# A change to a kernel

A Trainium2 kernel in Tile for eight cores. Each change is traced through the code before it is run; then its result is given, and at the end why.

## The inputs

From the reference program:

~~~python
kernel_name = 'mk_early_fusion_d1_tok_img512_r4_4e34ba'
~~~

The reference program's inputs, by name, type and shape, before any split over the cores:

~~~text
x: bfloat16 [8, 518, 518, 3]
txt: bfloat16 [8, 77, 128]
L0_tok_conv_w: bfloat16 [16, 16, 15, 128]
L0_tok_conv_b: bfloat16 [128]
L0_tok_gamma: bfloat16 [128]
L0_tok_beta: bfloat16 [128]
L0_tok_dense_w: bfloat16 [128, 128]
L0_tok_dense_b: bfloat16 [128]
L0_attn_W_in: bfloat16 [128, 1536]
L0_attn_b_in: bfloat16 [1536]
L0_attn_W_out: bfloat16 [512, 128]
L0_attn_b_out: bfloat16 [128]
L0_ffn_pos_w: bfloat16 [128, 1, 3]
L0_ffn_pos_b: bfloat16 [128]
L0_ffn_qkv_w: bfloat16 [384, 128]
L0_ffn_qkv_b: bfloat16 [384]
L0_ffn_wo_w: bfloat16 [128, 128]
L0_ffn_wo_b: bfloat16 [128]
~~~

## The kernel

This version passes the check below.

~~~python
import concourse.tile as tile
from concourse import mybir
F32 = mybir.dt.float32
BF = mybir.dt.bfloat16
Op = mybir.AluOpType
AF = mybir.ActivationFunctionType
T = 1101
NT = 9
G = 9
BIG = 64.0
def input_shard_spec():
    return {
        "x": (("core_a", "core_b", "hbm"), None, None, None),
        "txt": (("core_a", "core_b", "hbm"), None, None),
    }
def kernel(tc, ins, outs):
    nc = tc.nc
    V, S, P, TE = nc.vector, nc.scalar, nc.gpsimd, nc.tensor
    out = outs[0]
    def nt(i):
        return 128 if i < 8 else T - 1024
    with tc.sbuf_pool(name="const", bufs=1) as cp:
        ident = cp.tile([128, 128], BF, name="ident")
        V.memset(ident[:], 1.0)
        P.affine_select(out=ident[:], in_=ident[:], compare_op=Op.is_equal, fill=0.0, base=0, pattern=[[-1, 128]], channel_multiplier=1)
        identB = cp.tile([128, 128], BF, name="identB")
        V.tensor_scalar(out=identB[:], in0=ident[:], scalar1=BIG, scalar2=None, op0=Op.mult)
        identC = cp.tile([128, 128], BF, name="identC")
        V.tensor_scalar(out=identC[:], in0=ident[:], scalar1=2 * BIG, scalar2=None, op0=Op.mult)
        tri = cp.tile([128, 128], BF, name="tri")
        V.memset(tri[:], 0.0)
        P.affine_select(out=tri[:], in_=tri[:], compare_op=Op.is_ge, fill=-30000.0, base=0, pattern=[[1, 128]], channel_multiplier=-1)
        ones_r = cp.tile([1, 128], BF, name="ones_r")
        V.memset(ones_r[:], 1.0)
        onesd = cp.tile([128, 1], BF, name="onesd")
        V.memset(onesd[:], 1.0 / 128)
        cent = cp.tile([128, 128], BF, name="cent")
        V.tensor_scalar(out=cent[:], in0=ident[:], scalar1=-1.0 / 128, scalar2=None, op0=Op.add)
        neghalf = cp.tile([128, 16], F32, name="neghalf")
        V.memset(neghalf[:], -0.5)
        biasA = cp.tile([128, 1], F32, name="biasA")
        V.memset(biasA[:], -BIG)
        biasC = cp.tile([128, 1], F32, name="biasC")
        V.memset(biasC[:], -2 * BIG)
        h2c = cp.tile([128, NT, 128], F32, name="h2c")
        x2T = cp.tile([128, 1112], BF, name="x2T")
        V.memset(x2T[:], 0.0)
        mine = cp.tile([128, NT, 128], BF, name="mine")
        V.memset(mine[:, 8, :], 0.0)
        win = cp.tile([128, 3, 8, 64], BF, name="win")
        for s in range(3):
            nc.scalar.dma_start(out=win[:, s], in_=ins["L0_attn_W_in"][:, :].rearrange("p (a s c) -> p s a c", s=3, c=64)[:, s])
        wout = cp.tile([128, 4, 128], BF, name="wout")
        nc.scalar.dma_start(out=wout[:], in_=ins["L0_attn_W_out"][:, :].rearrange("(j p) c -> p j c", p=128))
        bin4 = cp.tile([4, 3, 2, 64], BF, name="bin4")
        for s in range(3):
            nc.scalar.dma_start(out=bin4[:, s], in_=ins["L0_attn_b_in"][:].rearrange("(p a s d) -> p s a d", p=4, a=2, s=3)[:, s])
        bout = cp.tile([1, 128], BF, name="bout")
        nc.scalar.dma_start(out=bout[:], in_=ins["L0_attn_b_out"][:].unsqueeze(0))
        wd = cp.tile([128, 128], BF, name="wd")
        nc.scalar.dma_start(out=wd[:], in_=ins["L0_tok_dense_w"][:, :])
        rows = cp.tile([8, 128], BF, name="rows")
        vecs = ["L0_tok_conv_b", "L0_tok_gamma", "L0_tok_beta", "L0_ffn_pos_b"]
        for k, nme in enumerate(vecs):
            nc.scalar.dma_start(out=rows[k : k + 1, :], in_=ins[nme][:].unsqueeze(0))
        bd = cp.tile([1, 128], BF, name="bd")
        nc.scalar.dma_start(out=bd[:], in_=ins["L0_tok_dense_b"][:].unsqueeze(0))
        fqkv = cp.tile([128, 3, 128], BF, name="fqkv")
        nc.scalar.dma_start(out=fqkv[:], in_=ins["L0_ffn_qkv_w"][:, :].rearrange("(s o) c -> o s c", s=3))
        fb = cp.tile([1, 3, 128], BF, name="fb")
        nc.scalar.dma_start(out=fb[:].rearrange("p a b -> p (a b)"), in_=ins["L0_ffn_qkv_b"][:].unsqueeze(0))
        wo = cp.tile([128, 128], BF, name="wo")
        nc.scalar.dma_start(out=wo[:], in_=ins["L0_ffn_wo_w"][:, :])
        wob = cp.tile([1, 128], BF, name="wob")
        nc.scalar.dma_start(out=wob[:], in_=ins["L0_ffn_wo_b"][:].unsqueeze(0))
        pw = cp.tile([128, 3], BF, name="pw")
        nc.scalar.dma_start(out=pw[:], in_=ins["L0_ffn_pos_w"][:, :, :].rearrange("c a k -> c (a k)"))
        txt = cp.tile([77, 128], BF, name="txt")
        nc.scalar.dma_start(out=txt[:], in_=ins["txt"][0, :, :])
        colv = cp.tile([128, 4], F32, name="colv")
        colb = cp.tile([128, 4], BF, name="colb")
        c0b = cp.tile([128, 128], F32, name="c0b")
        c1b = cp.tile([128, 128], F32, name="c1b")
        c2b = cp.tile([128, 128], F32, name="c2b")
        Ac = cp.tile([128, 128], BF, name="Ac")
        qb = cp.tile([128, 3, 4], F32, name="qb")
        qbv = cp.tile([128, 4], BF, name="qbv")
        wp = cp.tile([128, 3, 2, 2, 4, 32], BF, name="wp")
        V.memset(wp[:], 0.0)
        wv = cp.tile([128, 3, 128], BF, name="wv")
        wT = cp.tile([128, 3, 128], BF, name="wT")
        woT = cp.tile([128, 128], BF, name="woT")
        qkb = cp.tile([128, 2, 2], F32, name="qkb")
        bvo = cp.tile([128, 1], BF, name="bvo")
        pwf = cp.tile([128, 3], F32, name="pwf")
        pwq = cp.tile([128, 3], F32, name="pwq")
        fbp = cp.tile([1, 2, 2, 4, 32], BF, name="fbp")
        V.memset(fbp[:], 0.0)
        wpu = cp.tile([128, 2, 2, 4, 32], BF, name="wpu")
        V.memset(wpu[:], 0.0)
        with tc.psum_pool(name="psA", bufs=2) as pa:
            def small(shape, dt=F32):
                return pa.tile(shape, dt, name="s", tag="s")
            p_ = small([128, 8], BF)
            TE.transpose(p_[:, 0:4], rows[0:4, :], ident[0:4, 0:4])
            V.tensor_copy(out=colv[:], in_=p_[:, 0:4])
            V.tensor_copy(out=colb[:], in_=p_[:, 0:4])
            A_ = cp.tile([128, 128], BF, name="A_")
            V.tensor_scalar(out=A_[:], in0=wd[:], scalar1=colv[:, 1:2], scalar2=None, op0=Op.mult)
            p_ = small([128, 128])
            TE.matmul(p_[:], lhsT=cent[:], rhs=A_[:], start=True, stop=True)
            V.tensor_copy(out=Ac[:], in_=p_[:])
            p_ = small([128, 128])
            TE.matmul(p_[:], lhsT=colb[:, 2:3].to_broadcast([128, 128]), rhs=wd[:], start=True, stop=False)
            TE.matmul(p_[:], lhsT=ones_r[:], rhs=bd[:], start=False, stop=True)
            V.tensor_copy(out=c0b[:], in_=p_[:])
            p_ = small([128, 3, 4], BF)
            for s in range(3):
                TE.transpose(p_[:, s, :], bin4[:, s].rearrange('p a d -> p (a d)'), ident[0:4, 0:4])
            V.tensor_copy(out=qb[:], in_=p_[:])
            V.tensor_copy(out=qbv[:], in_=p_[:, 2, :])
            p_ = small([128, 128])
            for j in range(4):
                TE.matmul(p_[:], lhsT=qbv[:, j : j + 1].to_broadcast([128, 128]), rhs=wout[:, j, :], start=(j == 0), stop=False)
            TE.matmul(p_[:], lhsT=ones_r[:], rhs=bout[:], start=False, stop=True)
            V.tensor_copy(out=c1b[:], in_=p_[:])
            p_ = small([128, 4, 128], BF)
            for s in range(3):
                TE.transpose(p_[:, s, :], fqkv[:, s, :], ident[:])
            TE.transpose(p_[:, 3, :], wo[:], ident[:])
            V.tensor_copy(out=wT[:], in_=p_[:, 0:3, :])
            V.tensor_copy(out=woT[:], in_=p_[:, 3, :])
            V.tensor_copy(out=pwf[:], in_=pw[:])
            V.tensor_scalar(out=pwf[:, 1:2], in0=pwf[:, 1:2], scalar1=1.0, scalar2=None, op0=Op.add)
            sc = 128.0 ** -0.5
            V.tensor_scalar(out=pwq[:], in0=pwf[:], scalar1=sc, scalar2=None, op0=Op.mult)
            for k in range(3):
                V.tensor_scalar(out=wv[:, k, :], in0=wT[:, 2, :], scalar1=pwf[:, k : k + 1], scalar2=None, op0=Op.mult)
                for qk in range(2):
                    V.tensor_scalar(
                        out=wp[:, k, qk].rearrange("p g h s -> p (g h) s")[:, :, 0:16],
                        in0=wT[:, qk, :].rearrange("p (h d) -> p h d", d=16),
                        scalar1=(pwq if qk == 0 else pwf)[:, k : k + 1], scalar2=None, op0=Op.mult)
            for qk in range(2):
                V.tensor_copy(out=wpu[:, qk].rearrange("p g h s -> p (g h) s")[:, :, 0:16], in_=wT[:, qk, :].rearrange("p (h d) -> p h d", d=16))
                V.tensor_copy(out=fbp[:, qk].rearrange("p g h s -> p (g h) s")[:, :, 0:16], in_=fb[:, qk, :].rearrange("p (h d) -> p h d", d=16))
            p_ = small([128, 5])
            for qk in range(2):
                for g in range(2):
                    o = p_[:, qk * 2 + g : qk * 2 + g + 1]
                    TE.matmul(o, lhsT=wpu[:, qk, g].rearrange("p h s -> p (h s)"), rhs=colb[:, 3:4], start=True, stop=False)
                    TE.matmul(o, lhsT=fbp[:, qk, g].rearrange("p h s -> p (h s)"), rhs=ones_r[:, 0:1], start=False, stop=True)
            TE.matmul(p_[:, 4:5], lhsT=wT[:, 2, :], rhs=colb[:, 3:4], start=True, stop=False)
            TE.matmul(p_[:, 4:5], lhsT=fb[:, 2, :], rhs=ones_r[:, 0:1], start=False, stop=True)
            V.tensor_scalar(out=qkb[:, 0, :], in0=p_[:, 0:2], scalar1=sc, scalar2=None, op0=Op.mult)
            V.tensor_copy(out=qkb[:, 1, :], in_=p_[:, 2:4])
            V.tensor_copy(out=bvo[:], in_=p_[:, 4:5])
            p_ = small([128, 128])
            TE.matmul(p_[:], lhsT=bvo[:].to_broadcast([128, 128]), rhs=woT[:], start=True, stop=False)
            TE.matmul(p_[:], lhsT=ones_r[:], rhs=wob[:], start=False, stop=True)
            V.tensor_copy(out=c2b[:], in_=p_[:])
            with tc.sbuf_pool(name="act1", bufs=1) as ap, tc.sbuf_pool(name="wk1", bufs=3) as wk:
                h = ap.tile([128, NT, 128], F32, name="h")
                r1 = ap.tile([128, NT, 128], F32, name="r1")
                with tc.sbuf_pool(name="conv", bufs=1) as vp, tc.sbuf_pool(name="convx", bufs=2) as xp:
                    ws = []
                    cw = ins["L0_tok_conv_w"]
                    for s in range(5):
                        w_ = vp.tile([54, 18, 128], BF, name=f"ws{s}")
                        (P if s % 2 else V).memset(w_[:], 0.0)
                        off, u0 = ((1, 1), (0, 1), (2, 1), (1, 0), (1, 2))[s]
                        for c in range(3):
                            (nc.sync, nc.gpsimd)[c % 2].dma_start(
                                out=w_[off * 3 + c : off * 3 + c + 46 : 3, u0 : u0 + 16, :],
                                in_=cw[:, :, s * 3 + c, :].rearrange("u v d -> v u d"))
                        ws.append(w_)
                    weff = vp.tile([54, 18, 128], BF, name="weff")
                    for lo, n in ((0, 12), (12, 6)):
                        pb = pa.tile([128, 12, 128], F32, name="big", tag="big")
                        for u in range(0, n, 4):
                            m = min(4, n - u)
                            for s in range(5):
                                TE.matmul(pb[0:54, u : u + m, :], lhsT=ident[0:54, 0:54], rhs=ws[s][:, lo + u : lo + u + m, :], start=(s == 0), stop=(s == 4))
                        S.copy(out=weff[:, lo : lo + n, :], in_=pb[0:54, 0:n, :])
                    XT = vp.tile([54, 32, 514], BF, name="XT")
                    V.memset(XT[:, :, 0:1], 0.0)
                    x = ins["x"]
                    for r in range(4):
                        xt = xp.tile([128, 1544], BF, name="xt")
                        V.memset(xt[:, 0:4], 0.0)
                        nc.sync.dma_start(out=xt[:, 3:1542], in_=x[0, r * 128 : (r + 1) * 128, 0:513, :].rearrange("h w c -> h (w c)"))
                        for g in range(4):
                            pt = small([54, 8, 128], BF)
                            for k in range(8):
                                b = 48 * (g * 8 + k)
                                TE.transpose(pt[:, k, :], xt[:, b : b + 54], ident[:])
                            (V.tensor_copy if g % 2 else S.copy)(out=XT[:, g * 8 : g * 8 + 8, 1 + r * 128 : 129 + r * 128], in_=pt[:])
                    xr = vp.tile([1, 1544], BF, name="xr")
                    V.memset(xr[:, 0:4], 0.0)
                    nc.sync.dma_start(out=xr[:, 3:1542], in_=x[0, 512:513, 0:513, :].rearrange("h w c -> h (w c)"))
                    pt = small([54, 32])
                    for k in range(32):
                        TE.matmul(pt[:, k : k + 1], lhsT=xr[:, 48 * k : 48 * k + 54], rhs=ones_r[:, 0:1], start=True, stop=True)
                    V.tensor_copy(out=XT[:, :, 513:514], in_=pt[:].unsqueeze(2))
                    yT = vp.tile([128, 1024], BF, name="yT")
                    sq = vp.tile([128, 1024], BF, name="sq")
                    for hf in range(2):
                        py = small([128, 512])
                        for u in range(18):
                            r0 = hf * 256 + u
                            rhs = XT[:, :, r0 : r0 + 241 : 16].rearrange("p w r -> p r w")
                            TE.matmul(py[:], lhsT=weff[:, u, :], rhs=rhs, start=(u == 0), stop=(u == 17))
                        S.activation(out=yT[:, hf * 512 : hf * 512 + 512], in_=py[:], func=AF.Identity, bias=colv[:, 0:1])
                        pc = small([128, 512])
                        TE.matmul(pc[:], lhsT=cent[:], rhs=yT[:, hf * 512 : hf * 512 + 512], start=True, stop=True)
                        S.activation(out=sq[:, hf * 512 : hf * 512 + 512], in_=pc[:], func=AF.Square)
                    pv = small([128, 8])
                    for i in range(8):
                        TE.matmul(pv[:, i : i + 1], lhsT=sq[:, i * 128 : i * 128 + 128], rhs=onesd[:], start=True, stop=True)
                    rs = vp.tile([128, 8], F32, name="rs")
                    V.tensor_scalar(out=rs[:], in0=pv[:], scalar1=1e-3, scalar2=None, op0=Op.add)
                    P.tensor_tensor(out=rs[:], in0=rs[:], in1=neghalf[:, 0:8], op=Op.pow)
                    for i in range(8):
                        ph = small([128, 128])
                        TE.matmul(ph[:], lhsT=yT[:, i * 128 : i * 128 + 128], rhs=Ac[:], start=True, stop=True)
                        V.scalar_tensor_tensor(out=h[:, i, :], in0=ph[:], scalar=rs[:, i : i + 1], in1=c0b[:], op0=Op.mult, op1=Op.add)
                    V.tensor_copy(out=h[0:77, 8, :], in_=txt[:])
                x1T = ap.tile([128, NT * 128], BF, name="x1T")
                V.memset(x1T[:, T:], 0.0)
                QT = ap.tile([128, 4, NT * 128], BF, name="QT")
                KT = ap.tile([128, 4, NT * 128], BF, name="KT")
                V1 = ap.tile([128, NT, 8, 65], BF, name="V1")
                V.memset(V1[:, :, :, 64:65], 1.0)
                def ln(src, n, dst):
                    st = wk.tile([128, 6], F32, name="st")
                    mv = wk.tile([128, 2], F32, name="mv")
                    rr = wk.tile([128, 1], F32, name="rr")
                    V.bn_stats(st[:n], src)
                    V.bn_aggr(mv[:n], st[:n])
                    V.tensor_scalar(out=rr[:n], in0=mv[:n, 1:2], scalar1=1e-5, scalar2=None, op0=Op.add)
                    P.tensor_tensor(out=rr[:n], in0=rr[:n], in1=neghalf[:n, 0:1], op=Op.pow)
                    V.tensor_scalar(out=dst, in0=src, scalar1=mv[:n, 0:1], scalar2=rr[:n, 0:1], op0=Op.subtract, op1=Op.mult)
                for i in range(NT):
                    n = nt(i)
                    x1 = wk.tile([128, 128], BF, name="x1")
                    ln(h[:n, i, :], n, x1[:n])
                    pt = small([128, 128], BF)
                    TE.transpose(pt[:, :n], x1[:n, :], ident[:n, :n])
                    V.tensor_copy(out=x1T[:, i * 128 : i * 128 + n], in_=pt[:, :n])
                    P.tensor_tensor(out=r1[:n, i, :], in0=h[:n, i, :], in1=x1[:n], op=Op.add)
                    P.tensor_tensor(out=r1[:n, i, :], in0=r1[:n, i, :], in1=c1b[:n], op=Op.add)
                for j in range(4):
                    for s, dst in ((0, QT), (1, KT)):
                        pb = pa.tile([128, 1536], F32, name="big", tag="big")
                        for c, n in ((0, 512), (512, 512), (1024, 128)):
                            TE.matmul(pb[:, c : c + n], lhsT=win[:, s, 2 * j : 2 * j + 2, :].rearrange('p a d -> p (a d)'), rhs=x1T[:, c : c + n], start=True, stop=True)
                        if s == 0:
                            S.activation(out=dst[:, j, :], in_=pb[:, 0:1152], func=AF.Identity, bias=qb[:, s, j : j + 1])
                        else:
                            V.tensor_scalar(out=dst[:, j, :], in0=pb[:, 0:1152], scalar1=qb[:, s, j : j + 1], scalar2=None, op0=Op.add)
                for i in range(NT):
                    n = nt(i)
                    pv = small([128, 8, 64])
                    TE.matmul(pv[:n], lhsT=x1T[:, i * 128 : i * 128 + n], rhs=win[:, 2], start=True, stop=True)
                    (V.tensor_copy if i % 2 else S.copy)(out=V1[:n, i, :, 0:64], in_=pv[:n])
                for i in range(NT):
                    n = nt(i)
                    hp = (8, 4, 4, 2, 2, 2, 1, 1, 1)[i]
                    on = wk.tile([128, 8, 64], BF, name="on")
                    for hg in range(2):
                        po = small([128, 4, 65])
                        m = min(hp, 4)
                        for h0 in range(0, 4, m):
                            pb = pa.tile([128, 12, 128], F32, name="big", tag="big")
                            for hh in range(m):
                                j, a = h0 + hh, hg
                                for kt in range(i + 1):
                                    o = pb[:, hh * (i + 1) + kt, 0:n]
                                    TE.matmul(o, lhsT=KT[64 * a : 64 * a + 64, j, kt * 128 : kt * 128 + 128], rhs=QT[64 * a : 64 * a + 64, j, i * 128 : i * 128 + n], start=True, stop=(kt < i))
                                    if kt == i:
                                        TE.matmul(o, lhsT=ident[:], rhs=tri[:, 0:n], start=False, stop=True)
                            nb = m * (i + 1)
                            pe = wk.tile([128, 12, 128], BF, name="pe")
                            S.activation(out=pe[:, 0:nb, 0:n], in_=pb[:, 0:nb, 0:n], func=AF.Exp, scale=0.125)
                            for hh in range(m):
                                hd = 2 * (h0 + hh) + hg
                                for kt in range(i + 1):
                                    kn = nt(kt)
                                    TE.matmul(po[:n, h0 + hh, :], lhsT=pe[:kn, hh * (i + 1) + kt, 0:n], rhs=V1[:kn, kt, hd, :], start=(kt == 0), stop=(kt == i))
                        rc = wk.tile([128, 4, 1], F32, name="rc")
                        V.reciprocal(out=rc[:n], in_=po[:n, :, 64:65])
                        V.tensor_tensor(out=on[:n].rearrange('p (j a) d -> p a j d', a=2)[:, hg], in0=po[:n, :, 0:64], in1=rc[:n].to_broadcast([n, 4, 64]), op=Op.mult)
                    pt = small([128, 4, 128], BF)
                    for j in range(4):
                        TE.transpose(pt[:, j, :n], on[:n, 2 * j : 2 * j + 2, :].rearrange('p a d -> p (a d)'), ident[:n, :n])
                    oT = wk.tile([128, 4, 128], BF, name="oT")
                    V.tensor_copy(out=oT[:, :, :n], in_=pt[:, :, :n])
                    pw_ = small([128, 128])
                    for j in range(4):
                        TE.matmul(pw_[:n], lhsT=oT[:, j, :n], rhs=wout[:, j, :], start=(j == 0), stop=(j == 3))
                    h2 = wk.tile([128, 128], F32, name="h2")
                    V.tensor_tensor(out=h2[:n], in0=pw_[:n], in1=r1[:n, i, :], op=Op.add)
                    P.tensor_tensor(out=h2c[:n, i, :], in0=h2[:n], in1=c2b[:n], op=Op.add)
                    x2 = wk.tile([128, 128], BF, name="x2")
                    ln(h2[:n], n, x2[:n])
                    pt = small([128, 128], BF)
                    TE.transpose(pt[:, :n], x2[:n, :], ident[:n, :n])
                    V.tensor_copy(out=x2T[:, 1 + i * 128 : 1 + i * 128 + n], in_=pt[:, :n])
            QT2 = cp.tile([128, 8, 1104], BF, name="QT2")
            P.memset(QT2[:], 0.0)
            KT2 = cp.tile([128, 2, G, 123], BF, name="KT2")
            V2 = cp.tile([128, G, 8, 17], BF, name="V2")
            V.memset(V2[:, :, :, 16:17], 1.0)
            for g in range(2):
                pb = pa.tile([128, 1536], F32, name="big", tag="big")
                for c, n in ((0, 512), (512, 512), (1024, 77)):
                    for k in range(3):
                        TE.matmul(pb[:, c : c + n], lhsT=wp[:, k, 0, g].rearrange("p h s -> p (h s)"), rhs=x2T[:, c + k : c + k + n], start=(k == 0), stop=(k == 2))
                for hh in range(4):
                    sl = slice(32 * hh, 32 * hh + 16)
                    if hh % 2:
                        S.activation(out=QT2[sl, g * 4 + hh, 0:T], in_=pb[sl, 0:T], func=AF.Identity, bias=qkb[sl, 0, g : g + 1])
                    else:
                        V.tensor_scalar(out=QT2[sl, g * 4 + hh, 0:T], in0=pb[sl, 0:T], scalar1=qkb[sl, 0, g : g + 1], scalar2=None, op0=Op.add)
                pb = pa.tile([128, 3, 512], F32, name="big", tag="big")
                for c in range(G):
                    for k in range(3):
                        TE.matmul(pb[:, c // 3, (c % 3) * 123 : (c % 3) * 123 + 123], lhsT=wp[:, k, 1, g].rearrange("p h s -> p (h s)"),
                                  rhs=x2T[:, c + k : c + k + 9 * 122 + 1 : 9], start=(k == 0), stop=(k == 2))
                V.tensor_scalar(out=KT2[:, g].rearrange("p (a b) e -> p a (b e)", a=3), in0=pb[:, :, 0:369], scalar1=qkb[:, 1, g : g + 1], scalar2=None, op0=Op.add)
            for c in range(G):
                pv = small([128, 8, 16])
                for k in range(3):
                    TE.matmul(pv[:123], lhsT=x2T[:, c + k : c + k + 9 * 122 + 1 : 9], rhs=wv[:, k, :], start=(k == 0), stop=(k == 2))
                (V.tensor_copy if c % 2 else S.copy)(out=V2[:123, c, :, 0:16], in_=pv[:123])
        with tc.psum_pool(name="psB", bufs=1) as pbp, tc.sbuf_pool(name="wk2", bufs=3) as wk:
            nk = [123 if c < 3 else 122 for c in range(G)]
            units = [(i, hd) for i in range(NT) for hd in range(8)]
            U = len(units)
            Ls, l9s, cds, tbs, nbs, Ms, tps, PTs, paccs, vas, tp9s, PT9s = ({} for _ in range(12))
            def qs_(u):
                i, hd = units[u]
                return QT2[:, hd, i * 128 : i * 128 + nt(i)]
            def fill(u, b):
                L = Ls[u, b] = pbp.tile([128, 492], F32, name=f"L{b}", tag=f"L{b}", bufs=2)
                i, hd = units[u]
                TE.matmul(L[: nt(i), :], lhsT=qs_(u), rhs=KT2[:, hd // 4, 4 * b : 4 * b + 4, :], start=True, stop=True)
            def fill9(u):
                i, hd = units[u]
                l9 = l9s[u // 4] = pbp.tile([128, 4, 128], F32, name="l9", tag="l9", bufs=1)
                for k in range(4):
                    TE.matmul(l9[: nt(i), k, 0:123], lhsT=qs_(u + k), rhs=KT2[:, hd // 4, 8, :], start=True, stop=True)
            def cmax(u, c):
                i, hd = units[u]
                n = nt(i)
                if u not in cds:
                    cds[u] = wk.tile([128, G, 8], F32, name="cd")
                if c < 8:
                    V.max(cds[u][:n, c, :], Ls[u, c // 4][:n, (c % 4) * 123 : (c % 4) * 123 + nk[c]])
                else:
                    V.max(cds[u][:n, 8, :], l9s[u // 4][:n, hd % 4, 0 : nk[8]])
            def merge(u, step):
                i, hd = units[u]
                n = nt(i)
                cf = cds[u][:n].rearrange("p a b -> p (a b)")
                if step == 0:
                    if hd == 0:
                        tbs[i] = wk.tile([128, 8, 8], F32, name="tb")
                        vas[i] = wk.tile([128, 8, 8], F32, name="va")
                    V.max(vas[i][:n, hd], cf)
                elif step == 1:
                    V.match_replace(cf, vas[i][:n, hd], cf, -3.0e38)
                elif step == 2:
                    V.max(tbs[i][:n, hd, :], cf)
                else:
                    nb = nbs[u] = wk.tile([128, 1], F32, name="nb")
                    V.scalar_tensor_tensor(out=nb[:n], in0=vas[i][:n, hd, 0:1], scalar=2.0 ** -20, in1=tbs[i][:n, hd, 7:8], op0=Op.mult, op1=Op.subtract)
            def mask9(u):
                i, hd = units[u]
                n = nt(i)
                M9 = Ms[u, 9] = wk.tile([128, 4, 123], BF, name="M9")
                V.tensor_tensor(out=M9[:n], in0=l9s[u // 4][:n, :, 0:123], in1=tbs[i][:n, hd - 3 : hd + 1, 7:8].to_broadcast([n, 4, 123]), op=Op.is_ge)
            def sign(u, b):
                n = nt(units[u][0])
                M = Ms[u, b] = wk.tile([128, 492], BF, name="M", bufs=6)
                S.activation(out=M[:n], in_=Ls[u, b][:n, :], func=AF.Sign, bias=nbs[u][:n, 0:1])
            def tfill(u, b):
                i, hd = units[u]
                n = nt(i)
                tp = tps[u, b] = pbp.tile([128, 4, 128], F32, name="tp", tag="tp", bufs=2)
                for cc in range(4):
                    if b < 2:
                        c = 4 * b + cc
                        TE.matmul(tp[:123, cc, 0:n], lhsT=Ms[u, b][:n, cc * 123 : cc * 123 + 123], rhs=identB[:n, :n], start=True, stop=False)
                        TE.matmul(tp[:123, cc, 0:n], lhsT=KT2[:, hd // 4, c, :], rhs=qs_(u), start=False, stop=True)
                    else:
                        TE.matmul(tp[:123, cc, 0:n], lhsT=Ms[u, 9][:n, cc, :], rhs=identC[:n, :n], start=True, stop=False)
                        TE.matmul(tp[:123, cc, 0:n], lhsT=KT2[:, hd // 4, 8, :], rhs=qs_(u - 3 + cc), start=False, stop=True)
            def texp(u, b):
                n = nt(units[u][0])
                PT = PTs[u, b] = wk.tile([128, 4, 128], BF, name="PT")
                S.activation(out=PT[:123, :, 0:n], in_=tps[u, b][:123, :, 0:n], func=AF.Exp, bias=(biasA if b < 2 else biasC)[:123])
            def pv_(u, b):
                i, hd = units[u]
                n = nt(i)
                if hd == 0 and b == 0:
                    paccs[i] = pbp.tile([128, 8, 17], F32, name="pacc", tag="pacc", bufs=1)
                for cc in range(4):
                    c = 4 * b + cc if b < 2 else 8
                    h_ = hd if b < 2 else hd - 3 + cc
                    TE.matmul(paccs[i][:n, h_, :], lhsT=PTs[u, b][: nk[c], cc, 0:n], rhs=V2[: nk[c], c, h_, :],
                              start=(hd == 0 and c == 0), stop=(hd == 7 and b == 2 and cc == 3))
            ons, pfs = {}, {}
            def finish_(i, step):
                n = nt(i)
                if step == 0:
                    pacc = paccs[i]
                    rc = wk.tile([128, 8, 1], F32, name="rc")
                    V.reciprocal(out=rc[:n], in_=pacc[:n, :, 16:17])
                    on = ons[i] = wk.tile([128, 8, 16], BF, name="on")
                    V.tensor_tensor(out=on[:n], in0=pacc[:n, :, 0:16], in1=rc[:n].to_broadcast([n, 8, 16]), op=Op.mult)
                elif step == 1:
                    pt = pbp.tile([128, 128], BF, name="pt", tag="tp", bufs=2)
                    TE.transpose(pt[:, :n], ons[i][:n].rearrange("p a b -> p (a b)"), ident[:n, :n])
                    oT = ons[i] = wk.tile([128, 128], BF, name="oT")
                    S.copy(out=oT[:, :n], in_=pt[:, :n])
                elif step == 2:
                    pf = pbp.tile([128, 128], F32, name="pf", tag="pacc", bufs=1)
                    TE.matmul(pf[:n], lhsT=ons[i][:, :n], rhs=woT[:], start=True, stop=True)
                    V.tensor_tensor(out=mine[:n, i, :], in0=pf[:n], in1=h2c[:n, i, :], op=Op.add)
            jobs = []
            for u in range(U):
                jobs += [(u, 0), (u, 1)]
                if u % 4 == 3:
                    jobs.append((u, 2))
            for b in range(2):
                fill(0, b)
            fill9(0)
            for b in range(2):
                fill(1, b)
            for c in range(9):
                cmax(0, c)
            pend = []
            done_tile, fin = None, []
            def advance():
                j = pend.pop(0)
                pv_(*j)
                i, hd = units[j[0]]
                if j[1] == 2 and hd == 7:
                    fin.append([i, 0])
            for u in range(U):
                nx = u + 1 < U
                last = u % 4 == 3
                merge(u, 0)
                if nx:
                    cmax(u + 1, 0 if last else 8)
                merge(u, 1)
                if nx:
                    cmax(u + 1, 1 if last else 0)
                merge(u, 2)
                if nx:
                    cmax(u + 1, 2 if last else 1)
                merge(u, 3)
                for b in range(2):
                    sign(u, b)
                    if u + 2 < U:
                        fill(u + 2, b)
                if nx:
                    for c in range(3 if last else 2, 8):
                        cmax(u + 1, c)
                if fin:
                    finish_(*fin[0])
                    fin[0][1] += 1
                    if fin[0][1] == 3:
                        fin.pop(0)
                if last:
                    mask9(u)
                    if nx:
                        fill9(u + 1)
                        cmax(u + 1, 8)
                for b in (0, 1, 2) if last else (0, 1):
                    if len(pend) == 2:
                        texp(*pend[0])
                        tfill(u, b)
                        advance()
                    else:
                        tfill(u, b)
                    pend.append((u, b))
            while pend:
                texp(*pend[0])
                advance()
            for st in range(3):
                finish_(NT - 1, st)
        every = cp.tile([128, 8, NT * 128], BF, name="every")
        with tc.collective(replica_groups=[list(range(8))], shared_outs=[every[:]], sems=1) as cc:
            (recv,) = cc.sems
            cc.remote_dma_broadcast_einops(every[:], mine[:].rearrange("p a b -> p (a b)"), remote_sem=recv, repeat="R p f -> S p R f")
            cc.wait_inc(recv, 16, acquire=[every[:]])
        ev = every[:].rearrange("p b (t c) -> p b t c", c=128)
        for b in range(8):
            eng = (nc.sync, nc.scalar)[b % 2]
            eng.dma_start(out=out[b, 0:1024, :].rearrange("(t p) c -> p t c", p=128), in_=ev[:, b, 0:8, :])
            eng.dma_start(out=out[b, 1024:T, :], in_=ev[0:77, b, 8, :])
~~~

## The check

Each version is built for the chip and then run in the instruction-level simulator with its race detector on. The run must end, and the outputs must be finite and agree with the reference within bounds. A version can fail by a data race, a semaphore race, a deadlock, NaN or inf, wrong values, a read of memory that it has not written, or a refusal by the build. The simulator fills memory that was never written with NaN and refuses most reads of bytes that still belong to an earlier tile. Tile gives a tile its slot at its first write; tiles of one tag take their slots in the order in which the code first writes them, while other ready work may be reordered; a deadlock over slots is found when the kernel is built. The race detector takes semaphore waits and drains, with what follows from them, as order. Queue order serves between TensorE's matmuls and transposes, except in the row-tile case below; on another engine it does not order a compute instruction's write after an earlier compute instruction's read, whatever the distance. It also counts as data races, when nothing orders them, two engines on one PSUM bank and 32-partition quadrant, reads included; two matmuls from different row tiles of one tiling mode into one bank and quadrant; and two Pool instructions in which different Q7 cores both read or both write the same 16 partitions, the cores being counted from each operand's start partition. A wait on an engine's compute instruction covers its earlier compute instructions. Most reads of SBUF or PSUM bytes last written under another tensor's name are refused, padding included.

## Change 1, to the kernel above

~~~diff
--- before.py
+++ after.py
@@ -333,7 +333,7 @@
                 for k in range(3):
                     TE.matmul(pv[:123], lhsT=x2T[:, c + k : c + k + 9 * 122 + 1 : 9], rhs=wv[:, k, :], start=(k == 0), stop=(k == 2))
                 (V.tensor_copy if c % 2 else S.copy)(out=V2[:123, c, :, 0:16], in_=pv[:123])
-        with tc.psum_pool(name="psB", bufs=1) as pbp, tc.sbuf_pool(name="wk2", bufs=3) as wk:
+        with tc.psum_pool(name="psB", bufs=1) as pbp, tc.sbuf_pool(name="wk2", bufs=3) as wk, tc.manual_schedule(engines={mybir.EngineType.PE, mybir.EngineType.Activation, mybir.EngineType.DVE}):
             nk = [123 if c < 3 else 122 for c in range(G)]
             units = [(i, hd) for i in range(NT) for hd in range(8)]
             U = len(units)
@@ -398,7 +398,7 @@
                         TE.matmul(tp[:123, cc, 0:n], lhsT=KT2[:, hd // 4, 8, :], rhs=qs_(u - 3 + cc), start=False, stop=True)
             def texp(u, b):
                 n = nt(units[u][0])
-                PT = PTs[u, b] = wk.tile([128, 4, 128], BF, name="PT")
+                PT = PTs[u, b] = wk.tile([128, 4, 128], BF, name="PT", bufs=6)
                 S.activation(out=PT[:123, :, 0:n], in_=tps[u, b][:123, :, 0:n], func=AF.Exp, bias=(biasA if b < 2 else biasC)[:123])
             def pv_(u, b):
                 i, hd = units[u]
@@ -410,7 +410,12 @@
                     h_ = hd if b < 2 else hd - 3 + cc
                     TE.matmul(paccs[i][:n, h_, :], lhsT=PTs[u, b][: nk[c], cc, 0:n], rhs=V2[: nk[c], c, h_, :],
                               start=(hd == 0 and c == 0), stop=(hd == 7 and b == 2 and cc == 3))
-            ons, pfs = {}, {}
+            ons = {}
+            zer = wk.tile([128, 136], BF, name='zer', bufs=1)
+            V.memset(zer[:], 0.0)
+            def keep(i):
+                n = nt(i)
+                TE.matmul(paccs[i][:n].rearrange("p a b -> p (a b)"), lhsT=ident[:, :n], rhs=zer[:], start=False, stop=False)
             def finish_(i, step):
                 n = nt(i)
                 if step == 0:
@@ -420,7 +425,7 @@
                     on = ons[i] = wk.tile([128, 8, 16], BF, name="on")
                     V.tensor_tensor(out=on[:n], in0=pacc[:n, :, 0:16], in1=rc[:n].to_broadcast([n, 8, 16]), op=Op.mult)
                 elif step == 1:
-                    pt = pbp.tile([128, 128], BF, name="pt", tag="tp", bufs=2)
+                    pt = pbp.tile([128, 128], BF, name="pt", tag="pacc", bufs=1)
                     TE.transpose(pt[:, :n], ons[i][:n].rearrange("p a b -> p (a b)"), ident[:n, :n])
                     oT = ons[i] = wk.tile([128, 128], BF, name="oT")
                     S.copy(out=oT[:, :n], in_=pt[:, :n])
@@ -442,12 +447,10 @@
                 cmax(0, c)
             pend = []
             done_tile, fin = None, []
-            def advance():
-                j = pend.pop(0)
-                pv_(*j)
-                i, hd = units[j[0]]
-                if j[1] == 2 and hd == 7:
-                    fin.append([i, 0])
+            pvq = []
+            def flush():
+                while pvq:
+                    pv_(*pvq.pop(0))
             for u in range(U):
                 nx = u + 1 < U
                 last = u % 4 == 3
@@ -461,6 +464,10 @@
                 if nx:
                     cmax(u + 1, 2 if last else 1)
                 merge(u, 3)
+                if last:
+                    mask9(u)
+                    if nx:
+                        fill9(u + 1)
                 for b in range(2):
                     sign(u, b)
                     if u + 2 < U:
@@ -468,27 +475,31 @@
                 if nx:
                     for c in range(3 if last else 2, 8):
                         cmax(u + 1, c)
+                if last and nx:
+                    cmax(u + 1, 8)
+                fin = u % 8 == 1 and u > 1
                 if fin:
-                    finish_(*fin[0])
-                    fin[0][1] += 1
-                    if fin[0][1] == 3:
-                        fin.pop(0)
-                if last:
-                    mask9(u)
-                    if nx:
-                        fill9(u + 1)
-                        cmax(u + 1, 8)
+                    finish_(u // 8 - 1, 1)
                 for b in (0, 1, 2) if last else (0, 1):
                     if len(pend) == 2:
                         texp(*pend[0])
                         tfill(u, b)
-                        advance()
+                        pvq.append(pend.pop(0))
+                        if not fin:
+                            flush()
                     else:
                         tfill(u, b)
                     pend.append((u, b))
+                if fin:
+                    finish_(u // 8 - 1, 2)
+                if u % 8 == 0 and u:
+                    finish_(u // 8 - 1, 0)
+                if u > 1 and (u % 8) not in (0, 1, 2):
+                    for _ in range(0):
+                        keep(units[u - 1][0])
             while pend:
                 texp(*pend[0])
-                advance()
+                pv_(*pend.pop(0))
             for st in range(3):
                 finish_(NT - 1, st)
         every = cp.tile([128, 8, NT * 128], BF, name="every")
~~~

### Trace

1. The hunks, in order.
 - The phase-B `with` gains `tc.manual_schedule(engines={PE, Activation, DVE})`.
 - `PT` goes from 3 slots to 6.
 - `pfs` is dropped. `zer` (BF [128,136], one slot, memset) and `keep` are added.
 - The transpose tile `pt` of `finish_` step 1 moves from tag `tp` (2 slots) to tag `pacc` (1 slot).
 - `advance` is replaced by `pvq` and `flush`.
 - `mask9(u)` and `fill9(u + 1)` move before the signs and fills, and `cmax(u + 1, 8)` moves after the other column maxima.
 - `finish_` steps sit at fixed `u`: step 0 at the end of `u % 8 == 0`, steps 1 and 2 inside `u % 8 == 1`. The tail drains `pend` with `pv_`.

2. `manual_schedule`. Its body is not printed, and no builder rule for it is visible. Its name and engine set suggest that TensorE, ScalarE and VectorE keep the order of the code. The dangerous consequence is that a written order which needs a later instruction first would hang, so the remaining steps use that strict order.

3. `pend` by hand.
 - u=0 pushes (0,0),(0,1) with no pop.
 - u=1 pops (0,0),(0,1). `fin = u % 8 == 1 and u > 1` is false there, so both are flushed at once.
 - u=3 pops (2,0),(2,1),(3,0) and leaves (3,1),(3,2). u=4 pops those two.
 - u=7 leaves (7,1),(7,2). u=8 pops and flushes both, leaving (8,0),(8,1).
 
 All `pv_` of tile 0 are therefore issued before `finish_(0, 0)` at the end of u=8.

4. Tag `pacc`, one slot, with pt and pf now both in it. Does pacc(1) get its first write before pf(0)?
 - At u=9 `finish_(0, 1)` writes pt after pacc(0) was read by the reciprocal and the multiply at the end of u=8.
 - The loop then appends (8,0) and (8,1) to `pvq`, and `if not fin` stops the flush.
 - `finish_(0, 2)` then writes pf.
 - At u=10, b=0, `flush()` issues (8,0),(8,1),(9,0), and (8,0) creates pacc(1).
 
 The first writes run pacc(0), pt(0), pf(0), pacc(1). No `pv_` of tile 1 precedes pf(0), so the order closes.

5. Could the engines wait in a ring at u=9?
 - TensorE: fill(11,·), transpose, tfill(9,0), tfill(9,1), pf.
 - ScalarE: sign(9,0), sign(9,1), copy of pt, texp(8,0), texp(8,1).
 - VectorE: merges and maxima, then the final add at the end.
 - The transpose needs `on`, whose VectorE write is in u=8. The copy needs the transpose. tfill(9,0) needs the `tp` slot freed by texp(8,0), after the copy. pf needs the copy and the release of pt. The add needs pf.
 
 Every edge points backwards in code order, so there is no ring.

6. Tag `tp`, two slots, no longer shared with pt. When `pend` holds two jobs, both slots are full. `texp(*pend[0])` reads the older before `tfill(u, b)` takes its slot. At u=3, b=2 texp(3,0) frees one for (3,2). This holds at u=71 too: (71,2) takes the slot of (71,0), and the drain reads the last two.

7. `PT`, six slots. The peak is around u=10: (8,0),(8,1) held in `pvq` from u=9, plus (9,0) before the flush, which is three. When (9,1) is exponentiated the earlier ones already have their `pv_` issued. Six covers it. The writes and reads of `PT[:123, :, 0:n]` are unchanged.

8. `L0` and `L1`, two slots each. fill(u+2,b) reuses the slot of L(u,b). The readers of L(u,b) are cmax(u,0..7), issued in iteration u-1, and sign(u,b), issued just before the fill. At the start fill(0) and fill(1) occupy both slots, and u=0 signs before fill(2). All readers are earlier in the code.

9. `l9`, one slot. Is any reader of the old tile issued after `fill9(u + 1)`? At u=3 the readers are cmax(0..3,8) and `mask9(3)`. cmax(3,8) is issued at u=2 through `cmax(u + 1, 0 if last else 8)`, and mask9(3) directly precedes fill9(4). The new cmax(4,8) comes after fill9(4).

 `mask9` needs `tbs[i][:, 0:4, 7:8]`, written by merge step 2 for u=0..3, the last one a few lines above. At u=7 fill9(8) uses tile 1's queries and `l9s[2]`. At u=71 `nx` is false and nothing is filled.

 With the moved cmax, are all nine columns of cd(4) ready for merge(4,0)? Columns 0, 1, 2 come between merges, 3 to 7 from `range(3 if last else 2, 8)`, then 8. Yes.

10. Accumulation bits in `pacc`. The Trainium skill's PSUM page says a starting matmul clears the bits of the whole bank in the written quadrants, and later ones without the flag overwrite where a bit is clear. pt and pf leave bits in this bank, but `start=(hd == 0 and c == 0)` on (8i,0) is the first write to pacc(i), and TensorE writes land in issue order. The other columns then find clear bits. Tile 8 has n=77 for every write, so always the same three quadrants. Every later `pv_` of a tile follows its first.

11. Reads under another name in the shared bank. The copy reads `pt[:, :n]`, which the transpose writes on all 128 partitions. The add reads `pf[:n]`, 128 columns written by the matmul. The reciprocal and multiply read `pacc[:n, :, 0:17]`, written for all eight heads. n=77 gives an odd bf16 count; the PSUM page says the odd transpose zeroes the following half-word, and this falls inside pt's own padding and is not read. Closed.

12. `zer` and `keep`. `zer` is written and never read. `for _ in range(0)` calls `keep` zero times, so its `start=False` matmul is not issued. The memset is legal on VectorE.

13. Space. PSUM: L0 2, L1 2, l9 1, tp 2, pacc 1, which is eight banks. SBUF grows by about 3 KiB for PT plus a small `zer`. Growth is small.

14. Tail. Is tile 7 finished before tile 8 starts? finish_(7,0) falls at u=64, steps 1 and 2 at u=65, and pacc(8) first appears in u=66's flush. After u=71 `pend` is (71,1),(71,2); `pvq` was flushed at u=71, as `fin` is false. The drain issues both, then three steps run for tile 8. Steps for i = 0..7 each ran once, so every `mine[:, i, :]` is written. `fin` becoming a boolean harms nothing, since no list use of it remains.

15. Weighing. The riskiest new access is pt on the single `pacc` slot, where a delayed or early `pv_` would deadlock or misorder the slot. It closes with `if not fin: flush()` at u=9 and the flush at u=10. Ordered dependencies cover the bank's readers and writers, and no strict-order ring appears. The remaining doubt is `manual_schedule`, whose body is not printed. The forecast is a pass.

Verdict before the run: it passes the check (chance of passing: 87 in 100).

### Result

The version passed the check.

## Why change 1 passed

A near version deadlocked:

~~~text
concourse.bass_interp.DeadlockException: Deadlock detected!
Tile pt_2825 (needed by I-2826, InstMatmult from kernel.py::429) is waiting for a slot of tag 'tp' of pool 'psB' (bufs=2); all of that tag's slots are held by tp_2773, tp_2789.
If the tiles on a line above must be live at the same time, raise bufs= for their tag or give some of them another tag.
Core 0, ins I-2828, InstTensorCopy from kernel.py::431 deadlocked waiting for instruction I-2826, InstMatmult from kernel.py::429 to complete in instruction I-2828
Core 0, ins I-2830, InstActivation from kernel.py::402 deadlocked waiting for instruction I-2828, InstTensorCopy from kernel.py::431 to start in instruction I-2830
[cut]
~~~

From that version to this one (the hunks that bear on the fault; 2 others are left out):

~~~diff
--- before.py
+++ after.py
@@ -426,5 +426,5 @@
                     V.tensor_tensor(out=on[:n], in0=pacc[:n, :, 0:16], in1=rc[:n].to_broadcast([n, 8, 16]), op=Op.mult)
                 elif step == 1:
-                    pt = pbp.tile([128, 128], BF, name="pt", tag="tp", bufs=2)
+                    pt = pbp.tile([128, 128], BF, name="pt", tag="pacc", bufs=1)
                     TE.transpose(pt[:, :n], ons[i][:n].rearrange("p a b -> p (a b)"), ident[:n, :n])
                     oT = ons[i] = wk.tile([128, 128], BF, name="oT")
@@ -448,10 +448,8 @@
             pend = []
             done_tile, fin = None, []
-            def advance():
-                j = pend.pop(0)
-                pv_(*j)
-                i, hd = units[j[0]]
-                if j[1] == 2 and hd == 7:
-                    fin.append([i, 0])
+            pvq = []
+            def flush():
+                while pvq:
+                    pv_(*pvq.pop(0))
             for u in range(U):
                 nx = u + 1 < U
@@ -478,19 +476,23 @@
                     for c in range(3 if last else 2, 8):
                         cmax(u + 1, c)
-                if fin:
-                    finish_(*fin[0])
-                    fin[0][1] += 1
-                    if fin[0][1] == 3:
-                        fin.pop(0)
                 if last and nx:
                     cmax(u + 1, 8)
+                fin = u % 8 == 1 and u > 1
+                if fin:
+                    finish_(u // 8 - 1, 1)
                 for b in (0, 1, 2) if last else (0, 1):
                     if len(pend) == 2:
                         texp(*pend[0])
                         tfill(u, b)
-                        advance()
+                        pvq.append(pend.pop(0))
+                        if not fin:
+                            flush()
                     else:
                         tfill(u, b)
                     pend.append((u, b))
+                if fin:
+                    finish_(u // 8 - 1, 2)
+                if u % 8 == 0 and u:
+                    finish_(u // 8 - 1, 0)
                 if u > 1 and (u % 8) not in (0, 1, 2):
                     for _ in range(0):
~~~

The risk is the first write of `pt`. With PE, Activation and DVE under `tc.manual_schedule`, the message shows ScalarE held to code order: I-2830 waits for I-2828 "to start".

In the near version `pt` had `tag="tp", bufs=2`, and `finish_` step 1 stands before the loop that runs `texp(*pend[0])`. The message says both slots were held by `tp_2773` and `tp_2789`, the two tiles still in `pend`. The transpose (I-2826) waits for a slot, the copy (I-2828) waits for the transpose, and the `texp` activation (I-2830), likely the one that would free a slot, waits behind the copy.

`tag="pacc", bufs=1` breaks this ring. `finish_(u // 8 - 1, 0)` has read `pacc` at the end of u=8. At u=9 `if not fin: flush()` holds back (8,0) and (8,1), so the single slot serves pacc(0), pt(0), pf(0), then pacc(1) at u=10.

The older order created pacc(1) at u=9 but `pf` only at u=11, so in code order `pf` would wait for a slot whose release needs later matmuls (not run).

The kernel before the change has both tags but no manual schedule, so ready work such as `texp` could move ahead. The rule comes from the message and the code.

On a chip. No chip run of this version is shown, and a pass in the simulator leaves that open.

The trace in hindsight. No step that carried the verdict proved false. Two details were wrong without effect: step 1 says that `cmax(u + 1, 8)` moves after the other column maxima, where it already stood, and step 10 says that `pt` leaves bits in the bank, whereas the PSUM page says that a transpose with a 2-byte output sets none. Steps 4 and 5 decided it: the `pacc` order pacc(0), pt(0), pf(0), pacc(1), and the three engine queues at u=9, where every edge points backwards in code order. Recounted, u=9 pops (8,0) and (8,1), and u=10 at b=0 issues (8,0), (8,1), (9,0).

Step 6 noted that `tp` is no longer shared with `pt` and that two waiting jobs fill both slots, which is the ring the near version met. Step 2 rested on an unprinted body: that `manual_schedule` keeps code order was inferred from its name; the near version's message now supports it for ScalarE.

To carry over. When a change fixes engine order over tiles that share a few slots, check that each new tile's slot is freed by an instruction written before it on every queue involved, not by one that stands behind a reader of that new tile.
